# A change to a kernel

A Trainium2 kernel in raw Bass. Each change is traced through the code before it is run; then its result is given, and at the end why.

## The inputs

From the reference program:

~~~python
kernel_name = 'mk_seq_postln_d1_jaxref_r8_fe6ef7'
_drawn_inputs = setup_inputs
def setup_inputs(seed: int=0):
    np.random.seed(seed)
    _w = jnp.asarray
    def _L0_attn_setup():
        import jax, jax.numpy as jnp
        import numpy as np
        D = 128
        H = 16
        DH = D // H
        key = jax.random.key(seed)
        ks = jax.random.split(key, 7)
        s = 0.02
        return {'z': jax.random.normal(ks[0], (8, 128, D), dtype=jnp.float32), 'ln_w': jnp.ones((D,), dtype=jnp.float32), 'ln_b': jnp.zeros((D,), dtype=jnp.float32), 'W_qkv': jax.random.normal(ks[1], (D, 3 * D), dtype=jnp.float32) * s, 'b_qkv': jnp.zeros((3 * D,), dtype=jnp.float32), 'W_proj': jax.random.normal(ks[2], (D, D), dtype=jnp.float32) * s, 'b_proj': jnp.zeros((D,), dtype=jnp.float32)}
    _L0_attn_in = _L0_attn_setup()
    def _L0_ffn_setup():
        import jax, jax.numpy as jnp
        import numpy as np
        D = 128
        N_EXP = 8
        TOP_K = 1
        key = jax.random.key(seed)
        ks = jax.random.split(key, 7)
        s = 0.02
        return {'x': jax.random.normal(ks[0], (4, 256, D), jnp.float32), 'gate_w': jax.random.normal(ks[1], (D, N_EXP), jnp.float32) * s, 'gate_b': jnp.zeros((N_EXP,), jnp.float32), 'w1': jax.random.normal(ks[2], (N_EXP, D, 4 * D), jnp.float32) * s, 'b1': jnp.zeros((N_EXP, 4 * D), jnp.float32), 'w2': jax.random.normal(ks[3], (N_EXP, 4 * D, D), jnp.float32) * s, 'b2': jnp.zeros((N_EXP, D), jnp.float32)}
    _L0_ffn_in = _L0_ffn_setup()
    _d = {'L0_attn_z': _L0_attn_in['z'], 'L0_attn_ln_w': _L0_attn_in['ln_w'], 'L0_attn_ln_b': _L0_attn_in['ln_b'], 'L0_attn_W_qkv': _L0_attn_in['W_qkv'], 'L0_attn_b_qkv': _L0_attn_in['b_qkv'], 'L0_attn_W_proj': _L0_attn_in['W_proj'], 'L0_attn_b_proj': _L0_attn_in['b_proj'], 'L0_ffn_gate_w': _L0_ffn_in['gate_w'], 'L0_ffn_gate_b': _L0_ffn_in['gate_b'], 'L0_ffn_w1': _L0_ffn_in['w1'], 'L0_ffn_b1': _L0_ffn_in['b1'], 'L0_ffn_w2': _L0_ffn_in['w2'], 'L0_ffn_b2': _L0_ffn_in['b2']}
    _x0 = _d['L0_attn_z']
    _d['L0_attn_z'] = jax.random.normal(jax.random.fold_in(jax.random.key(seed), 1), (8, 512, 128), dtype=_x0.dtype)
    del _x0
    return _d
def setup_inputs(seed=0):
    import zlib
    import numpy as np
    out = dict(_drawn_inputs(seed))
    spreads = {'L0_attn_ln_w': (1.0, 0.6),
     'L0_attn_ln_b': (0.0, 0.8),
     'L0_attn_b_qkv': (0.0, 0.665),
     'L0_attn_b_proj': (0.0, 0.1),
     'L0_ffn_gate_b': (0.0, 0.5),
     'L0_ffn_b1': (0.0, 0.8),
     'L0_ffn_b2': (0.0, 0.474)}
    factors = {'L0_attn_W_qkv': 8.0,
     'L0_attn_W_proj': 4.265,
     'L0_ffn_gate_w': 3.063,
     'L0_ffn_w1': 5.991,
     'L0_ffn_w2': 5.461}
    for name, (base, spread) in spreads.items():
        noise = np.random.default_rng([zlib.crc32(name.encode()), seed]).standard_normal(out[name].shape)
        drawn = base * np.exp(spread * noise) if base else spread * noise
        out[name] = jnp.asarray(drawn.astype(out[name].dtype))
    for name, factor in factors.items():
        out[name] = (out[name] * factor).astype(out[name].dtype)
    return out
~~~

## The kernel

This version passes the check below. Parts that the changes do not touch are left out, as marked.

~~~python
import concourse.bass as bass
from concourse import mybir
from contextlib import ExitStack
F32 = mybir.dt.float32
BF16 = mybir.dt.bfloat16
I32 = mybir.dt.int32
U32 = mybir.dt.uint32
ALU = mybir.AluOpType
ACT = mybir.ActivationFunctionType
AX = mybir.AxisListType
P = 128
B, S, D = 8, 512, 128
H, DH = 16, 8
E, FF = 8, 512
QB = S // P
TILES = B * QB
GRP = 4
NG = H // GRP
UNITS = B * NG
PARTS = 3
ROWS = PARTS * PARTS * DH
KROWS = 96
HW = 32
EPS = 1e-5
SCALE = DH ** -0.5
ROW = D + 2
CAP = TILES * P + P
STEP = 4
NT = -(-(TILES + E - 1) // STEP) * STEP
FC = FF // P
PROJECT_AT = {(1, 1): 0, (1, 2): 1, (1, 3): 2, (2, 1): 3}
RESIDUAL_AT = {(1, 2): 0, (1, 3): 1, (2, 0): 2, (2, 2): 3}
FAR = 1 << 20
ROUND = 1.5 * 2.0 ** 23
def build(nc, z, ln_w, ln_b, w_qk, w_v, b_qk, b_v, w_proj, b_proj, gate_w, gate_b, w1, b1, w2, b2, out):
    ctx = ExitStack()
    with ctx:
        def sb(name, shape, dt=F32):
            return ctx.enter_context(nc.sbuf_tensor(name, shape, dt))
        def sem(name):
            return ctx.enter_context(nc.semaphore(name))
        q_parts = nc.dram_tensor("q_parts", (B, PARTS * DH, H, S), BF16).ap()
        k_parts = nc.dram_tensor("k_parts", (B, 5 * DH, H, S), BF16).ap()
        routed = nc.dram_tensor("routed", (E * CAP, ROW), F32).ap()
        ident = sb("ident", [P, P])
# ... lines 46 to 50 left out
        half = sb("half", [P, QB])
# ... lines 52 to 58 left out
        bp_sb = sb("bp_sb", [P, D])
        gw_sb = sb("gw_sb", [P, E])
        gb_sb = sb("gb_sb", [P, E])
        w1_sb = sb("w1_sb", [P, E * FF])
        w2_sb = sb("w2_sb", [P, E * FC * D])
        b1_sb = sb("b1_sb", [P, E * FF])
        b2_sb = sb("b2_sb", [P, E * D])
        x_sb = sb("x_sb", [P, TILES, D])
        v_all = sb("v_all", [P, TILES, D])
        mv = sb("mv", [P, TILES, 2])
# ... lines 69 to 71 left out
        zn = sb("zn", [P, 2, QB, D])
        znT = sb("znT", [P, 2, S])
        rest = sb("rest", [P, 2, 2, S])
# ... lines 75 to 82 left out
        probs = sb("probs", [P, 2 * GRP, S])
        oT = sb("oT", [P, NG, S])
# ... lines 85 to 92 left out
        x1T = sb("x1T", [P, S])
# ... lines 94 to 109 left out
        after, after_w = sb("after", [1, NT, E - 1]), sb("after_w", [1, NT, E - 1])
        table_f, table = sb("table_f", [1, 2, NT]), sb("table", [1, 2, NT], I32)
        limit = sb("limit", [1, 1])
        pre, hid = rest[:, 0], rest[:, 1]
        hidT = zn[:, :, :, :].rearrange("p k t d -> p k (t d)")
        rows_x = sb("rows_x", [P, STEP, D])
        rows = sb("rows", [P, STEP, ROW])
        xT = sb("xT", [P, 2, P])
        yb = oT[:, 0, :].rearrange("p (k d) -> p k d", d=D)
        res = oT[:, 1, :].rearrange("p (k d) -> p k d", d=D)
        res_number = sb("res_number", [P, STEP], I32)
        fstats = sb("fstats", [P, STEP, 6])
        fmean, fvar, frstd = (sb(n, [P, STEP]) for n in ("fmean", "fvar", "frstd"))
        final = x1T[:, :].rearrange("p (k d) -> p k d", d=D)
        out_number = sb("out_number", [P, STEP], I32)
        ps = ctx.enter_context(nc.psum_tensor("ps", [P, 8, 512], F32))
        MISC = 7
        names = """consts consts2 weights moe_weights ident_ok stat_link stat_ok ve_ok rstd_ok ones_in bv_ok
# ... lines 128 to 132 left out
            link numbers_ok route_link table_ok routed_out
            later_zn later_twice later_zb later_zT later_znT later_q later_k later_qk_copied later_hi later_rest
            later_mid later_lo later_v
            rowsx_free xT_ok xTc_ok mm1_ok add_ok gelu_ok hT_ok hTc_ok mm2_ok yb_ok res_ok fstat_ok
            fmom_link frstd_ok final_ok stored""".split()
        sm = {n: sem(n) for n in names}
        pr = {n: [sem(f"{n}{k}") for k in range(2)] for n in
              "zn_ok zT_ok znT_ok q_ok k_ok v_ok hi_ok rest_ok mid_ok lo_ok v_all_ok".split()}
        z_in = [sem(f"z_in{b}") for b in range(B)]
        rows_in = [sem(f"rows_in{k}") for k in range(STEP)]
        rowsx_in = [sem(f"rowsx_in{k}") for k in range(STEP)]
        loaded = [sem(f"unit_loaded{g}") for g in range(NG)]
        mrow_in = [sem(f"mrow_in{g}") for g in range(NG)]
        parts_out = [sem(f"parts_out{k}") for k in range(2)]
        LOAD = 16 * 7
        STORE = 16 * 3
        NP = 10
        block = ctx.enter_context(nc.Block())
        def rows_of(ob):
            return y_last if isinstance(ob, int) and ob == B - 1 else y_sb
        def heads(rows_):
            return rows_[:, :].rearrange("p (o n) -> p o n", o=1).to_broadcast([PARTS, GRP, S])
        def moments(eng, st, mean, var, sem_, before):
            sq, dif, dd, both = (mom[:, k, :] for k in range(4))
            eng.tensor_tensor(sq, st[:, :, 2], st[:, :, 5], ALU.add).then_inc(sem_, 1)
            eng.tensor_tensor(dif, st[:, :, 1], st[:, :, 4], ALU.subtract).then_inc(sem_, 1)
            eng.tensor_tensor(both, st[:, :, 1], st[:, :, 4], ALU.add).then_inc(sem_, 1)
            eng.wait_ge(sem_, before + 3)
            eng.tensor_scalar(mean, both, 0.5, None, ALU.mult).then_inc(sem_, 1)
            eng.tensor_tensor(dd, dif, dif, ALU.mult).then_inc(sem_, 1)
            eng.wait_ge(sem_, before + 5)
            eng.tensor_scalar(dd, dd, 0.25, EPS, ALU.mult, ALU.add).then_inc(sem_, 1)
            eng.wait_ge(sem_, before + 6)
            eng.tensor_scalar(sq, sq, 1.0 / D, None, ALU.mult).then_inc(sem_, 1)
            eng.wait_ge(sem_, before + 7)
            eng.tensor_tensor(var, dd, sq, ALU.add).then_inc(sem_, 1)
        MOMENTS = 8
        @block.sync
        def _(sp):
# ... lines 172 to 184 left out
            def store_parts(b, par):
                sp.dma_start(q_parts[bass.ds(b, 1)].rearrange("o (t d) h n -> (o d h) t n", t=PARTS),
                             parts[:, par, 0]).then_inc(parts_out[par], 16)
                kd = k_parts[bass.ds(b, 1)].rearrange("o (t d) h n -> (o d h) t n", t=5)
                sp.dma_start(kd[:, 0:PARTS, :], parts[:, par, 1]).then_inc(parts_out[par], 16)
                sp.dma_start(kd[:, PARTS:5, :], parts[:, par, 1, 0:2]).then_inc(parts_out[par], 16)
# ... lines 191 to 216 left out
            mrow_out(0, 0)
            def slots(b, first, last, later, stored):
                for g in range(NG):
                    s = NG * b + g
                    if not (last and g > 0):
                        if not (first and g == 0):
                            sp.wait_ge(sm["pair_ok"], 2 * QB * s)
                        if g == 1 and first:
                            load(b + 1, 0, lambda: sp.wait_ge(parts_out[1], STORE))
                        elif g == 1:
                            load(b + 1, 0, lambda: sp.wait_ge(parts_out[0], STORE * (b + 1)))
                        else:
                            load(b + (g + 3) // NG, (g + 3) % NG)
                    if not (last and g == NG - 1):
                        mrow_out(s + 1, (g + 1) % NG)
                    if g == 0 and stored:
                        sp.wait_ge(sm["later_lo"], 2 * b)
                        store_parts(b + 1, 0)
            slots(0, True, False, True, False)
            sp.dma_start(w1_sb[:, :].rearrange("p (e f) -> p e f", e=E), w1.rearrange("e d f -> d e f"))\
              .then_inc(sm["moe_weights"], 16)
            sp.dma_start(w2_sb[:, :].rearrange("p (e c d) -> p (e c) d", e=E, d=D),
                         w2.rearrange("e (c f) d -> f (e c) d", f=P)).then_inc(sm["moe_weights"], 16)
            sp.dma_start(b1_sb[:, :], row(b1)).then_inc(sm["moe_weights"], 16)
            sp.dma_start(b2_sb[:, :], row(b2)).then_inc(sm["moe_weights"], 16)
            with sp.Fori(1, B - 2) as b:
                slots(b, False, False, True, True)
            slots(B - 2, False, False, False, True)
            slots(B - 1, False, True, False, False)
            def first_row(i):
                return sp.value_load(table[0:1, 0, bass.ds(i, 1)], min_val=0, max_val=E * CAP - P)
            def load_x(i, k, at):
                sp.dma_start(rows_x[:, k, :], routed[bass.ds(at, P), 0:D]).then_inc(rowsx_in[k], 16)
            def load_rows(i, k, at):
                sp.dma_start(rows[:, k, :], routed[bass.ds(at, P), :]).then_inc(rows_in[k], 16)
            sp.wait_ge(sm["table_ok"], 1)
            sp.wait_ge(sm["routed_out"], 16 * (TILES + E))
            for k in range(STEP):
                at = first_row(k)
                load_x(k, k, at)
                load_rows(k, k, at)
            with sp.Fori(0, NT // STEP - 1) as r:
                for k in range(STEP):
                    at = first_row(STEP * (r + 1) + k)
                    sp.wait_ge(sm["xT_ok"], STEP * r + k + 1)
                    load_x(STEP * (r + 1) + k, k, at)
                    sp.wait_ge(sm["res_ok"], 2 * (STEP * r + k + 1))
                    load_rows(STEP * (r + 1) + k, k, at)
            sp.wait_ge(sm["stored"], 16 * NT)
        @block.gpsimd
        def _(pool):
            pool.memset(ident[:, :], 0.0).then_inc(sm["ident_ok"], 1)
            pool.memset(ones_b[:, :], 1.0).then_inc(sm["ident_ok"], 1)
            pool.memset(half[:, :], -0.5)
# ... lines 271 to 275 left out
            pool.wait_ge(sm["ident_ok"], 4)
            pool.tensor_copy(ident_b[:, :], ident[:, :]).then_inc(sm["ident_ok"], 1)
            def rstd_of(b):
                r = slice(QB * b, QB * (b + 1))
                pool.wait_ge(sm["stat_ok"], b + 1)
                pool.tensor_scalar(ve[:, r], mv[:, r, 1], EPS, None, ALU.add).then_inc(sm["ve_ok"], 1)
                pool.wait_ge(sm["ve_ok"], b + 1)
                pool.tensor_tensor(rstd[:, r], ve[:, r], half[:, :], ALU.pow).then_inc(sm["rstd_ok"], 1)
            rstd_of(0)
            rstd_of(1)
            for side in range(2):
                for par in range(2):
                    pool.wait_ge(pr["mid_ok"][par], side + 1)
                    pool.tensor_tensor(parts[:, par, side, 2], rest[:, par, side], parts[:, par, side, 1],
                                       ALU.subtract).then_inc(pr["lo_ok"][par], 1)
            pool.memset(token[:, :], 0.0)
            for at, pat, start, ch in ((0, [[CAP, E]], 0, 0), (E, [[-1, E]], E, 0), (2 * E, [[0, 1]], 0, 1),
# ... lines 293 to 365 left out
            def route(ob):
                PL = QB + 7
# ... lines 368 to 392 left out
            def slots(b, first, last, later):
                for g in range(NG):
                    if not (last and g == NG - 1):
                        split_maxima(NG * b + g + 1)
                    if not (first and g == 0) and not (last and g > 0):
                        pool.wait_ge(sm["pv_ok"], QB * (NG * b + g))
                        values(b if g == 0 else b + 1, (g - 1) % NG)
                    if g == 0 and b > 1:
                        route(b - 2)
                        next_numbers(b - 1)
                    if g == 1 and later:
                        later_zn(b)
                    if g == 2:
                        if not first:
                            norm_of(b - 1)
                            x1_of(b - 1)
                        if later:
                            twice(b)
                    if g == 3 and later:
                        later_rests(b)
                        later_lows(b)
# ... lines 414 to 424 left out
            for e in range(E):
                pool.indirect_dma_start(routed[:, :], bass.IndirectOffsetOnAxis(ap=pad_slot[:, e:e + 1], axis=0),
                                        pad_row[:, :], None).then_inc(sm["routed_out"], 16)
            def store(r):
                pool.wait_ge(sm["fstat_ok"], STEP * (r + 1))
                moments(pool, fstats, fmean[:, :], fvar[:, :], sm["fmom_link"], MOMENTS * r)
                pool.wait_ge(sm["fmom_link"], MOMENTS * (r + 1))
                pool.tensor_tensor(frstd[:, :], fvar[:, :], half[:, :], ALU.pow).then_inc(sm["frstd_ok"], 1)
                pool.wait_ge(sm["final_ok"], r + 1)
                for k in range(STEP):
                    pool.indirect_dma_start(
                        out[:, :], bass.IndirectOffsetOnAxis(ap=out_number[:, k:k + 1].bitcast(U32), axis=0),
                        final[:, k, :], None, bounds_check=TILES * P - 1, oob_is_err=False)\
                        .then_inc(sm["stored"], 16)
            for r in range(NT // STEP):
                store(r)
        @block.vector
        def _(dve):
            V = nc.vector
            def z_stats(b):
                dve.wait_ge(z_in[b], 16)
                for t in range(QB):
                    V.bn_stats(zstats[:, QB * b + t, :], x_sb[:, QB * b + t, :]).then_inc(sm["stat_link"], 1)
                dve.wait_ge(sm["stat_link"], QB * b + QB)
                for t in range(QB):
# ... lines 450 to 515 left out
            def over_tiles(a):
                return a.rearrange("p (o e) -> p o e", o=1).to_broadcast([P, QB, E])
            def over_experts(a):
                return a[:, :].rearrange("p (t o) -> p t o", o=1).to_broadcast([P, QB, E])
# ... lines 520 to 639 left out
            link(V.tensor_scalar(table_f[:, 0, :], table_f[:, 0, :], limit[:, :], None, ALU.min))
            V.tensor_copy(table[:, :, :], table_f[:, :, :]).then_inc(sm["table_ok"], 1)
            dve.wait_ge(sm["table_ok"], 1)
            dve.wait_ge(sm["moe_weights"], 64)
            def add_bias(i, k):
                e = dve.value_load(table[0:1, 1, bass.ds(i, 1)], min_val=0, max_val=E - 1)
                dve.wait_ge(sm["mm1_ok"], i + 1)
                if not (isinstance(i, int) and i < 2):
                    dve.wait_ge(sm["gelu_ok"], i - 1)
                V.tensor_tensor(pre[:, k % 2, :], ps[:, 1 + k % 2, :], b1_sb[:, bass.ds(e * FF, FF)], ALU.add)\
                 .then_inc(sm["add_ok"], 1)
            def combine(i, k, r):
                e = dve.value_load(table[0:1, 1, bass.ds(i, 1)], min_val=0, max_val=E - 1)
                dve.wait_ge(rows_in[k], 16 * (r + 1))
                dve.wait_ge(sm["mm2_ok"], i + 1)
                V.tensor_tensor(yb[:, k, :], ps[:, 4 + k % 2, 0:D], b2_sb[:, bass.ds(e * D, D)], ALU.add)\
                 .then_inc(sm["yb_ok"], 1)
                V.tensor_copy(res_number[:, k:k + 1], rows[:, k, D + 1:ROW].bitcast(I32)).then_inc(sm["res_ok"], 1)
                dve.wait_ge(sm["yb_ok"], i + 1)
                V.scalar_tensor_tensor(out=res[:, k, :], in0=yb[:, k, :], scalar=rows[:, k, D:D + 1],
                                       in1=rows[:, k, 0:D], op0=ALU.mult, op1=ALU.add).then_inc(sm["res_ok"], 1)
                dve.wait_ge(sm["res_ok"], 2 * i + 2)
                V.bn_stats(fstats[:, k, :], res[:, k, :]).then_inc(sm["fstat_ok"], 1)
            def finish(r):
                dve.wait_ge(sm["frstd_ok"], r + 1)
                if not (isinstance(r, int) and r == 0):
                    dve.wait_ge(sm["stored"], 16 * STEP * r)
                V.tensor_copy(out_number[:, :], res_number[:, :])
                for k in range(STEP):
                    last = V.tensor_scalar(final[:, k, :], res[:, k, :], fmean[:, k:k + 1], frstd[:, k:k + 1],
                                           ALU.subtract, ALU.mult)
                last.then_inc(sm["final_ok"], 1)
            def steps(r, first, last):
                for k in range(STEP):
                    i = STEP * r + k
                    if k == 1 and not first:
                        finish(r - 1)
                        dve.wait_ge(sm["final_ok"], r)
                    if k > 0:
                        combine(i - 1, k - 1, r)
                    elif not first:
                        combine(i - 1, STEP - 1, r - 1)
                    if not (last and k >= STEP - 2):
                        add_bias(i + 2, (k + 2) % STEP)
            add_bias(0, 0)
            add_bias(1, 1)
            steps(0, True, False)
            with dve.Fori(1, NT // STEP - 1) as r:
                steps(r, False, False)
            steps(NT // STEP - 1, False, True)
            combine(NT - 1, STEP - 1, NT // STEP - 1)
            finish(NT // STEP - 1)
        @block.scalar
        def _(act):
            A = nc.scalar
            act.wait_ge(sm["weights"], 16 * NP)
            for par in range(2):
                act.wait_ge(pr["zT_ok"][par], 1)
                A.activation(znT[:, par, :], ps[:, par, :], ACT.Identity, bias=ln_bc[:, 0:1],
                             scale=ln_wc[:, 0:1]).then_inc(pr["znT_ok"][par], 1)
            for side, name in ((0, "q_ok"), (1, "k_ok")):
                for par in range(2):
                    act.wait_ge(pr[name][par], 1)
                    A.activation(parts[:, par, side, 0], ps[:, 2 + 2 * side + par, :], ACT.Identity,
                                 bias=b_qkc[:, side:side + 1]).then_inc(pr["hi_ok"][par], 1)
                for par in range(2):
                    act.wait_ge(pr["rest_ok"][par], side + 1)
                    A.activation(parts[:, par, side, 1], rest[:, par, side], ACT.Copy)\
                     .then_inc(pr["mid_ok"][par], 1)
            for par in range(2):
                act.wait_ge(pr["v_ok"][par], 1)
                A.activation(v_all[:, QB * par:QB * (par + 1), :].rearrange("p c d -> p (c d)"),
                             ps[:, 6 + par, :], ACT.Copy).then_inc(pr["v_all_ok"][par], 1)
            def exps(s, kc, jp):
                n = 2 * QB * s + 2 * kc + jp
                act.wait_ge(sm["pair_ok"], n + 1)
                if not (isinstance(s, int) and s == 0 and kc < 2):
                    act.wait_ge(sm["pv_ok"], QB * s + kc - 1)
# ... lines 718 to 760 left out
            def slots(b, first, last, later):
                for g in range(NG):
                    s = NG * b + g
                    for kc in range(QB):
                        if kc == 1 and not (last and g == NG - 1):
                            act.wait_ge(mrow_in[g], 48 * (b + 1))
                            copy_mrow(s + 1)
                        exps(s, kc, 0)
                        exps(s, kc, 1)
                        if kc == 0 and not (first and g == 0):
                            copy_pv(s - 1, (g - 1) % NG, None if first else b)
                        if not first:
                            if (g, kc) in PROJECT_AT:
                                copy_oT(b - 1, PROJECT_AT[g, kc])
                            if (g, kc) == (3, 1):
                                copy_x1T(b - 1)
                            if (g, kc) == (3, 3):
                                gate_exp(b - 1)
                        if later:
                            if (g, kc) == (2, 2):
                                later_znT(b)
                            if (g, kc) == (2, 3):
                                later_copy(b, 0, first)
                            if (g, kc) == (3, 0):
                                later_copy(b, 1, first)
                            if (g, kc) == (3, 1):
                                later_his(b)
                            if (g, kc) == (3, 2):
                                later_values(b)
                            if (g, kc) == (3, 3):
                                later_mids(b)
# ... lines 792 to 801 left out
            gate_exp(B - 1)
            def copy_xT(i, k):
                act.wait_ge(sm["xT_ok"], i + 1)
                if not (isinstance(i, int) and i < 2):
                    act.wait_ge(sm["mm1_ok"], i - 1)
                A.activation(xT[:, k % 2, :], ps[:, 0, 0:P], ACT.Copy).then_inc(sm["xTc_ok"], 1)
            def gelu(i, k):
                act.wait_ge(sm["add_ok"], i + 1)
                if not (isinstance(i, int) and i < 2):
                    act.wait_ge(sm["hT_ok"], i - 1)
                A.activation(hid[:, k % 2, :], pre[:, k % 2, :], ACT.Gelu).then_inc(sm["gelu_ok"], 1)
            def copy_hT(i, k):
                act.wait_ge(sm["hT_ok"], i + 1)
                if not (isinstance(i, int) and i < 2):
                    act.wait_ge(sm["mm2_ok"], i - 1)
                A.activation(hidT[:, k % 2, :], ps[:, 3, :], ACT.Copy).then_inc(sm["hTc_ok"], 1)
            def steps(r, last):
                for k in range(STEP):
                    i = STEP * r + k
                    if not (last and k == STEP - 1):
                        gelu(i + 1, (k + 1) % STEP)
                    copy_hT(i, k)
                    if not (last and k >= STEP - 3):
                        copy_xT(i + 3, (k + 3) % STEP)
            for i in range(3):
                copy_xT(i, i)
            gelu(0, 0)
            steps(0, False)
            with act.Fori(1, NT // STEP - 1) as r:
                steps(r, False)
            steps(NT // STEP - 1, True)
        @block.tensor
        def _(pe):
            T = nc.tensor
# ... lines 836 to 1007 left out
            def slots(b, first, last, later):
                for g in range(NG):
                    s = NG * b + g
                    pe.wait_ge(mrow_in[g], 48 * (b + 1))
                    more = not (last and g >= 2)
                    if more:
                        pe.wait_ge(loaded[(g + 2) % NG], LOAD * (b + (g + 2) // NG + 1))
                    def ahead(kc, qb):
                        if more:
                            maximum_scores(s + 2, (g + 2) % NG, kc, qb)
                    for kc in range(QB):
                        ahead(kc, 0)
                        scores(s, g, kc, 0)
                        scores(s, g, kc, 1)
                        ahead(kc, 1)
                        scores(s, g, kc, 2)
                        scores(s, g, kc, 3)
                        ahead(kc, 2)
                        before_pv(b, g, kc, first, last, later)
                        if kc > 0:
                            pv(s, g, kc - 1)
                        elif not (first and g == 0):
                            pv(s - 1, (g - 1) % NG, QB - 1)
                        ahead(kc, 3)
                        after_pv(b, g, kc, first, last, later)
# ... lines 1033 to 1048 left out
            for qb in range(QB):
                to_channels(ob, qb)
                project(ob, qb)
            pe.wait_ge(sm["y_ok"], TILES)
            x1_transposes(ob)
            gate_logits(ob)
            expert_ranks(ob)
            pe.wait_ge(sm["table_ok"], 1)
            pe.wait_ge(sm["moe_weights"], 64)
            def expert_of(i):
                return pe.value_load(table[0:1, 1, bass.ds(i, 1)], min_val=0, max_val=E - 1)
            def transpose_rows(i, k, r):
                pe.wait_ge(rowsx_in[k], 16 * (r + 1))
                if not (isinstance(i, int) and i == 0):
                    pe.wait_ge(sm["xTc_ok"], i)
                T.transpose(ps[:, 0, 0:P], rows_x[:, k, :], ident[:, :]).then_inc(sm["xT_ok"], 1)
            def up(i, k, e):
                pe.wait_ge(sm["xTc_ok"], i + 1)
                if not (isinstance(i, int) and i < 2):
                    pe.wait_ge(sm["add_ok"], i - 1)
                T.matmul(ps[:, 1 + k % 2, :], xT[:, k % 2, :], w1_sb[:, bass.ds(e * FF, FF)],
                         start=True, stop=True).then_inc(sm["mm1_ok"], 1)
            def transpose_hidden(i, k):
                pe.wait_ge(sm["gelu_ok"], i + 1)
                if not (isinstance(i, int) and i == 0):
                    pe.wait_ge(sm["hTc_ok"], i)
                for c in range(FC):
                    last = T.transpose(ps[:, 3, P * c:P * (c + 1)], hid[:, k % 2, P * c:P * (c + 1)],
                                       ident[:, :])
                last.then_inc(sm["hT_ok"], 1)
            def down(i, k, e):
                pe.wait_ge(sm["hTc_ok"], i + 1)
                if not (isinstance(i, int) and i < 2):
                    pe.wait_ge(sm["yb_ok"], i - 1)
                for c in range(FC):
                    last = T.matmul(ps[:, 4 + k % 2, 0:D], hidT[:, k % 2, P * c:P * (c + 1)],
                                    w2_sb[:, bass.ds(e * (FC * D) + c * D, D)],
                                    start=(c == 0), stop=(c == FC - 1))
                last.then_inc(sm["mm2_ok"], 1)
            def steps(r, last):
                for k in range(STEP):
                    i = STEP * r + k
                    e_down = expert_of(i)
                    if not (last and k >= STEP - 2):
                        e_up = expert_of(i + 2)
                    transpose_hidden(i, k)
                    if not (last and k >= STEP - 2):
                        up(i + 2, (k + 2) % STEP, e_up)
                    if not (last and k >= STEP - 3):
                        transpose_rows(i + 3, (k + 3) % STEP, r + (k + 3) // STEP)
                    down(i, k, e_down)
            transpose_rows(0, 0, 0)
            transpose_rows(1, 1, 0)
            up(0, 0, expert_of(0))
            up(1, 1, expert_of(1))
            transpose_rows(2, 2, 0)
            steps(0, False)
            with pe.Fori(1, NT // STEP - 1) as r:
                steps(r, False)
            steps(NT // STEP - 1, True)
_INS = ["z", "ln_w", "ln_b", "w_qk", "w_v", "b_qk", "b_v", "w_proj", "b_proj", "gate_w", "gate_b",
        "w1", "b1", "w2", "b2"]
def kernel(**inputs):
    import numpy as np
    import concourse.bacc as bacc
    from concourse.bass_utils import run_bass_kernel_spmd
    def given(name):
        return np.asarray(inputs[name])
    z = given("L0_attn_z")
    w_qkv, b_qkv = given("L0_attn_W_qkv"), given("L0_attn_b_qkv")
    by_channel = np.arange(D).reshape(H, DH).T.ravel()
    qk = np.concatenate([by_channel, D + by_channel])
    arrays = {
        "z": z.reshape(B * S, D), "ln_w": given("L0_attn_ln_w"), "ln_b": given("L0_attn_ln_b"),
        "w_qk": w_qkv[:, qk], "w_v": w_qkv[:, 2 * D:], "b_qk": b_qkv[qk], "b_v": b_qkv[2 * D:],
        "w_proj": given("L0_attn_W_proj"), "b_proj": given("L0_attn_b_proj"),
        "gate_w": given("L0_ffn_gate_w"), "gate_b": given("L0_ffn_gate_b"),
        "w1": given("L0_ffn_w1"), "b1": given("L0_ffn_b1").reshape(E * FF),
        "w2": given("L0_ffn_w2"), "b2": given("L0_ffn_b2").reshape(E * D),
    }
    arrays = {n: np.ascontiguousarray(arrays[n]) for n in _INS}
    nc = bacc.Bacc("TRN2", target_bir_lowering=False, num_devices=1)
    args = [nc.dram_tensor(n, arrays[n].shape, mybir.dt.from_np(arrays[n].dtype), kind="ExternalInput").ap()
            for n in _INS]
    out = nc.dram_tensor("out", (B * S, D), F32, kind="ExternalOutput").ap()
    build(nc, *args, out)
    r = run_bass_kernel_spmd(nc, [arrays], core_ids=[0])
    return r.results[0]["out"].reshape(B, S, D)
~~~

## The check

Each version is built for the chip and then run in the instruction-level simulator with its race detector on. The run must end, and the outputs must be finite and agree with the reference within bounds. A version can fail by a data race, a semaphore race, a deadlock, NaN or inf, wrong values, a read of memory that it has not written, or a refusal by the build. The simulator fills memory that was never written with NaN and refuses most reads of bytes that still belong to an earlier tile. The race detector takes semaphore waits and drains, with what follows from them, as order. Queue order serves between TensorE's matmuls and transposes, except in the row-tile case below; on another engine it does not order a compute instruction's write after an earlier compute instruction's read, whatever the distance. It also counts as data races, when nothing orders them, two engines on one PSUM bank and 32-partition quadrant, reads included; two matmuls from different row tiles of one tiling mode into one bank and quadrant; and two Pool instructions in which different Q7 cores both read or both write the same 16 partitions, the cores being counted from each operand's start partition. A wait on an engine's compute instruction covers its earlier compute instructions. Most reads of SBUF or PSUM bytes last written under another tensor's name are refused, padding included.

## Change 1, to the kernel above

~~~diff
--- before.py
+++ after.py
@@ -25,14 +25,19 @@
 SCALE = DH ** -0.5
 ROW = D + 2
 CAP = TILES * P + P
-STEP = 4
+STEP = 8
 NT = -(-(TILES + E - 1) // STEP) * STEP
+GROUP = 4
 FC = FF // P
+B1 = FF
+B2 = B1 + FC
+WCOLS = B2 + D
 PROJECT_AT = {(1, 1): 0, (1, 2): 1, (1, 3): 2, (2, 1): 3}
 RESIDUAL_AT = {(1, 2): 0, (1, 3): 1, (2, 0): 2, (2, 2): 3}
 FAR = 1 << 20
+IN_RANGE = "the table is made of these values"
 ROUND = 1.5 * 2.0 ** 23
-def build(nc, z, ln_w, ln_b, w_qk, w_v, b_qk, b_v, w_proj, b_proj, gate_w, gate_b, w1, b1, w2, b2, out):
+def build(nc, z, ln_w, ln_b, w_qk, w_v, b_qk, b_v, w_proj, b_proj, gate_w, gate_b, w1, b1t, w2, b2, out):
     ctx = ExitStack()
     with ctx:
         def sb(name, shape, dt=F32):
@@ -59,10 +64,8 @@
         bp_sb = sb("bp_sb", [P, D])
         gw_sb = sb("gw_sb", [P, E])
         gb_sb = sb("gb_sb", [P, E])
-        w1_sb = sb("w1_sb", [P, E * FF])
+        w1_sb = sb("w1_sb", [P, E * WCOLS])
         w2_sb = sb("w2_sb", [P, E * FC * D])
-        b1_sb = sb("b1_sb", [P, E * FF])
-        b2_sb = sb("b2_sb", [P, E * D])
         x_sb = sb("x_sb", [P, TILES, D])
         v_all = sb("v_all", [P, TILES, D])
         mv = sb("mv", [P, TILES, 2])
@@ -110,18 +113,17 @@
         after, after_w = sb("after", [1, NT, E - 1]), sb("after_w", [1, NT, E - 1])
         table_f, table = sb("table_f", [1, 2, NT]), sb("table", [1, 2, NT], I32)
         limit = sb("limit", [1, 1])
-        pre, hid = rest[:, 0], rest[:, 1]
-        hidT = zn[:, :, :, :].rearrange("p k t d -> p k (t d)")
-        rows_x = sb("rows_x", [P, STEP, D])
-        rows = sb("rows", [P, STEP, ROW])
-        xT = sb("xT", [P, 2, P])
-        yb = oT[:, 0, :].rearrange("p (k d) -> p k d", d=D)
-        res = oT[:, 1, :].rearrange("p (k d) -> p k d", d=D)
-        res_number = sb("res_number", [P, STEP], I32)
-        fstats = sb("fstats", [P, STEP, 6])
-        fmean, fvar, frstd = (sb(n, [P, STEP]) for n in ("fmean", "fvar", "frstd"))
-        final = x1T[:, :].rearrange("p (k d) -> p k d", d=D)
-        out_number = sb("out_number", [P, STEP], I32)
+        spare = probs[:, :, :].rearrange("p k n -> p (k n)")
+        chosen = spare[:, 0:GROUP * WCOLS].rearrange("p (k c) -> p k c", c=WCOLS)
+        rows = spare[:, GROUP * WCOLS:GROUP * WCOLS + STEP * ROW].rearrange("p (k r) -> p k r", r=ROW)
+        hidT = rest[:, 0]
+        xT = rest[:, 1, 0, 0:2 * P].rearrange("p (k n) -> p k n", n=P)
+        yb = rest[:, 1, 1, 0:2 * D].rearrange("p (k d) -> p k d", d=D)
+        res = oT[:, 0:2].rearrange("p h (k d) -> p h k d", d=D)
+        final = oT[:, 2:4].rearrange("p h (k d) -> p h k d", d=D)
+        fstats = sb("fstats", [P, 2, GROUP, 6])
+        fmean, fvar, frstd, fshift = (sb(n, [P, GROUP]) for n in ("fmean", "fvar", "frstd", "fshift"))
+        out_number = sb("out_number", [P, 2, GROUP], I32)
         ps = ctx.enter_context(nc.psum_tensor("ps", [P, 8, 512], F32))
         MISC = 7
         names = """consts consts2 weights moe_weights ident_ok stat_link stat_ok ve_ok rstd_ok ones_in bv_ok
@@ -133,17 +135,17 @@
             link numbers_ok route_link table_ok routed_out
             later_zn later_twice later_zb later_zT later_znT later_q later_k later_qk_copied later_hi later_rest
             later_mid later_lo later_v
-            rowsx_free xT_ok xTc_ok mm1_ok add_ok gelu_ok hT_ok hTc_ok mm2_ok yb_ok res_ok fstat_ok
-            fmom_link frstd_ok final_ok stored""".split()
+            chosen_ok xT_ok xTc_ok mm1_ok gelu_ok mm2_ok yb_ok res_ok fstat_ok
+            fmom_link frstd_ok final_ok""".split()
         sm = {n: sem(n) for n in names}
         pr = {n: [sem(f"{n}{k}") for k in range(2)] for n in
               "zn_ok zT_ok znT_ok q_ok k_ok v_ok hi_ok rest_ok mid_ok lo_ok v_all_ok".split()}
         z_in = [sem(f"z_in{b}") for b in range(B)]
         rows_in = [sem(f"rows_in{k}") for k in range(STEP)]
-        rowsx_in = [sem(f"rowsx_in{k}") for k in range(STEP)]
         loaded = [sem(f"unit_loaded{g}") for g in range(NG)]
         mrow_in = [sem(f"mrow_in{g}") for g in range(NG)]
         parts_out = [sem(f"parts_out{k}") for k in range(2)]
+        stored = [sem(f"stored{h}") for h in range(2)]
         LOAD = 16 * 7
         STORE = 16 * 3
         NP = 10
@@ -233,36 +235,34 @@
                         sp.wait_ge(sm["later_lo"], 2 * b)
                         store_parts(b + 1, 0)
             slots(0, True, False, True, False)
-            sp.dma_start(w1_sb[:, :].rearrange("p (e f) -> p e f", e=E), w1.rearrange("e d f -> d e f"))\
+            w1e = w1_sb[:, :].rearrange("p (e c) -> p e c", e=E)
+            sp.dma_start(w1e[:, :, 0:FF], w1.rearrange("e d f -> d e f"))\
               .then_inc(sm["moe_weights"], 16)
             sp.dma_start(w2_sb[:, :].rearrange("p (e c d) -> p (e c) d", e=E, d=D),
                          w2.rearrange("e (c f) d -> f (e c) d", f=P)).then_inc(sm["moe_weights"], 16)
-            sp.dma_start(b1_sb[:, :], row(b1)).then_inc(sm["moe_weights"], 16)
-            sp.dma_start(b2_sb[:, :], row(b2)).then_inc(sm["moe_weights"], 16)
+            sp.dma_start(w1e[:, :, B1:B2], b1t).then_inc(sm["moe_weights"], 16)
+            sp.dma_start(w1e[:, :, B2:WCOLS], b2.rearrange("(o e) d -> o e d", o=1).to_broadcast([P, E, D]))\
+              .then_inc(sm["moe_weights"], 16)
             with sp.Fori(1, B - 2) as b:
                 slots(b, False, False, True, True)
             slots(B - 2, False, False, False, True)
             slots(B - 1, False, True, False, False)
             def first_row(i):
-                return sp.value_load(table[0:1, 0, bass.ds(i, 1)], min_val=0, max_val=E * CAP - P)
-            def load_x(i, k, at):
-                sp.dma_start(rows_x[:, k, :], routed[bass.ds(at, P), 0:D]).then_inc(rowsx_in[k], 16)
-            def load_rows(i, k, at):
+                return nc.values_load(table[0:1, 0, bass.ds(i, 1)], engines=(mybir.EngineType.SP,), min_val=0,
+                                      max_val=E * CAP - P, skip_runtime_bounds_check_because=IN_RANGE)
+            def load_rows(k, at):
                 sp.dma_start(rows[:, k, :], routed[bass.ds(at, P), :]).then_inc(rows_in[k], 16)
             sp.wait_ge(sm["table_ok"], 1)
             sp.wait_ge(sm["routed_out"], 16 * (TILES + E))
             for k in range(STEP):
-                at = first_row(k)
-                load_x(k, k, at)
-                load_rows(k, k, at)
+                load_rows(k, first_row(k))
             with sp.Fori(0, NT // STEP - 1) as r:
                 for k in range(STEP):
                     at = first_row(STEP * (r + 1) + k)
-                    sp.wait_ge(sm["xT_ok"], STEP * r + k + 1)
-                    load_x(STEP * (r + 1) + k, k, at)
-                    sp.wait_ge(sm["res_ok"], 2 * (STEP * r + k + 1))
-                    load_rows(STEP * (r + 1) + k, k, at)
-            sp.wait_ge(sm["stored"], 16 * NT)
+                    sp.wait_ge(sm["fstat_ok"], STEP * r + k + 1)
+                    load_rows(k, at)
+            for h in range(2):
+                sp.wait_ge(stored[h], 16 * NT // 2)
         @block.gpsimd
         def _(pool):
             pool.memset(ident[:, :], 0.0).then_inc(sm["ident_ok"], 1)
@@ -425,19 +425,24 @@
             for e in range(E):
                 pool.indirect_dma_start(routed[:, :], bass.IndirectOffsetOnAxis(ap=pad_slot[:, e:e + 1], axis=0),
                                         pad_row[:, :], None).then_inc(sm["routed_out"], 16)
-            def store(r):
-                pool.wait_ge(sm["fstat_ok"], STEP * (r + 1))
-                moments(pool, fstats, fmean[:, :], fvar[:, :], sm["fmom_link"], MOMENTS * r)
-                pool.wait_ge(sm["fmom_link"], MOMENTS * (r + 1))
-                pool.tensor_tensor(frstd[:, :], fvar[:, :], half[:, :], ALU.pow).then_inc(sm["frstd_ok"], 1)
-                pool.wait_ge(sm["final_ok"], r + 1)
-                for k in range(STEP):
+            def store(n):
+                h = n % 2
+                pool.wait_ge(sm["fstat_ok"], GROUP * (n + 1))
+                moments(pool, fstats[:, h], fmean[:, :], fvar[:, :], sm["fmom_link"], (MOMENTS + 2) * n)
+                pool.wait_ge(sm["fmom_link"], (MOMENTS + 2) * n + MOMENTS)
+                pool.tensor_tensor(frstd[:, :], fvar[:, :], half[:, :], ALU.pow).then_inc(sm["fmom_link"], 1)
+                pool.wait_ge(sm["fmom_link"], (MOMENTS + 2) * n + MOMENTS + 1)
+                pool.tensor_tensor(fshift[:, :], fmean[:, :], frstd[:, :], ALU.mult).then_inc(sm["fmom_link"], 1)
+                pool.wait_ge(sm["fmom_link"], (MOMENTS + 2) * (n + 1))
+                pool.tensor_scalar(fshift[:, :], fshift[:, :], -1.0, None, ALU.mult).then_inc(sm["frstd_ok"], 1)
+                pool.wait_ge(sm["final_ok"], n + 1)
+                for k in range(GROUP):
                     pool.indirect_dma_start(
-                        out[:, :], bass.IndirectOffsetOnAxis(ap=out_number[:, k:k + 1].bitcast(U32), axis=0),
-                        final[:, k, :], None, bounds_check=TILES * P - 1, oob_is_err=False)\
-                        .then_inc(sm["stored"], 16)
-            for r in range(NT // STEP):
-                store(r)
+                        out[:, :], bass.IndirectOffsetOnAxis(ap=out_number[:, h, k:k + 1].bitcast(U32), axis=0),
+                        final[:, h, k, :], None, bounds_check=TILES * P - 1, oob_is_err=False)\
+                        .then_inc(stored[h], 16)
+            for n in range(NT // GROUP):
+                store(n)
         @block.vector
         def _(dve):
             V = nc.vector
@@ -641,54 +646,47 @@
             V.tensor_copy(table[:, :, :], table_f[:, :, :]).then_inc(sm["table_ok"], 1)
             dve.wait_ge(sm["table_ok"], 1)
             dve.wait_ge(sm["moe_weights"], 64)
-            def add_bias(i, k):
-                e = dve.value_load(table[0:1, 1, bass.ds(i, 1)], min_val=0, max_val=E - 1)
-                dve.wait_ge(sm["mm1_ok"], i + 1)
-                if not (isinstance(i, int) and i < 2):
-                    dve.wait_ge(sm["gelu_ok"], i - 1)
-                V.tensor_tensor(pre[:, k % 2, :], ps[:, 1 + k % 2, :], b1_sb[:, bass.ds(e * FF, FF)], ALU.add)\
-                 .then_inc(sm["add_ok"], 1)
-            def combine(i, k, r):
-                e = dve.value_load(table[0:1, 1, bass.ds(i, 1)], min_val=0, max_val=E - 1)
+            def choose(i, k):
+                e = nc.values_load(table[0:1, 1, bass.ds(i, 1)], engines=(mybir.EngineType.DVE,), min_val=0,
+                                   max_val=E - 1, skip_runtime_bounds_check_because=IN_RANGE)
+                if not (isinstance(i, int) and i < GROUP):
+                    dve.wait_ge(sm["gelu_ok"], i - GROUP + 1)
+                    dve.wait_ge(sm["yb_ok"], i - GROUP + 1)
+                V.tensor_copy(chosen[:, k % GROUP, :], w1_sb[:, bass.ds(e * WCOLS, WCOLS)])\
+                 .then_inc(sm["chosen_ok"], 1)
+            def add_bias(i, k, r):
                 dve.wait_ge(rows_in[k], 16 * (r + 1))
                 dve.wait_ge(sm["mm2_ok"], i + 1)
-                V.tensor_tensor(yb[:, k, :], ps[:, 4 + k % 2, 0:D], b2_sb[:, bass.ds(e * D, D)], ALU.add)\
+                V.tensor_tensor(yb[:, k % 2, :], ps[:, 4 + k % 2, 0:D], chosen[:, k % GROUP, B2:WCOLS], ALU.add)\
                  .then_inc(sm["yb_ok"], 1)
-                V.tensor_copy(res_number[:, k:k + 1], rows[:, k, D + 1:ROW].bitcast(I32)).then_inc(sm["res_ok"], 1)
+            def combine(i, k, r):
+                h, c = k // GROUP, k % GROUP
+                if c == 0 and not (isinstance(r, int) and r == 0):
+                    dve.wait_ge(stored[h], 16 * GROUP * r)
                 dve.wait_ge(sm["yb_ok"], i + 1)
-                V.scalar_tensor_tensor(out=res[:, k, :], in0=yb[:, k, :], scalar=rows[:, k, D:D + 1],
+                V.scalar_tensor_tensor(out=res[:, h, c, :], in0=yb[:, k % 2, :], scalar=rows[:, k, D:D + 1],
                                        in1=rows[:, k, 0:D], op0=ALU.mult, op1=ALU.add).then_inc(sm["res_ok"], 1)
-                dve.wait_ge(sm["res_ok"], 2 * i + 2)
-                V.bn_stats(fstats[:, k, :], res[:, k, :]).then_inc(sm["fstat_ok"], 1)
-            def finish(r):
-                dve.wait_ge(sm["frstd_ok"], r + 1)
-                if not (isinstance(r, int) and r == 0):
-                    dve.wait_ge(sm["stored"], 16 * STEP * r)
-                V.tensor_copy(out_number[:, :], res_number[:, :])
-                for k in range(STEP):
-                    last = V.tensor_scalar(final[:, k, :], res[:, k, :], fmean[:, k:k + 1], frstd[:, k:k + 1],
-                                           ALU.subtract, ALU.mult)
-                last.then_inc(sm["final_ok"], 1)
+                V.tensor_copy(out_number[:, h, c:c + 1], rows[:, k, D + 1:ROW].bitcast(I32))
+                dve.wait_ge(sm["res_ok"], i + 1)
+                V.bn_stats(fstats[:, h, c, :], res[:, h, c, :]).then_inc(sm["fstat_ok"], 1)
             def steps(r, first, last):
                 for k in range(STEP):
                     i = STEP * r + k
-                    if k == 1 and not first:
-                        finish(r - 1)
-                        dve.wait_ge(sm["final_ok"], r)
-                    if k > 0:
-                        combine(i - 1, k - 1, r)
-                    elif not first:
-                        combine(i - 1, STEP - 1, r - 1)
+                    before = (i - 1, (k - 1) % STEP, r if k > 0 else r - 1)
+                    if not (first and k == 0):
+                        add_bias(*before)
                     if not (last and k >= STEP - 2):
-                        add_bias(i + 2, (k + 2) % STEP)
-            add_bias(0, 0)
-            add_bias(1, 1)
+                        choose(i + 2, (k + 2) % STEP)
+                    if not (first and k == 0):
+                        combine(*before)
+            choose(0, 0)
+            choose(1, 1)
             steps(0, True, False)
             with dve.Fori(1, NT // STEP - 1) as r:
                 steps(r, False, False)
             steps(NT // STEP - 1, False, True)
+            add_bias(NT - 1, STEP - 1, NT // STEP - 1)
             combine(NT - 1, STEP - 1, NT // STEP - 1)
-            finish(NT // STEP - 1)
         @block.scalar
         def _(act):
             A = nc.scalar
@@ -806,30 +804,37 @@
                     act.wait_ge(sm["mm1_ok"], i - 1)
                 A.activation(xT[:, k % 2, :], ps[:, 0, 0:P], ACT.Copy).then_inc(sm["xTc_ok"], 1)
             def gelu(i, k):
-                act.wait_ge(sm["add_ok"], i + 1)
-                if not (isinstance(i, int) and i < 2):
-                    act.wait_ge(sm["hT_ok"], i - 1)
-                A.activation(hid[:, k % 2, :], pre[:, k % 2, :], ACT.Gelu).then_inc(sm["gelu_ok"], 1)
-            def copy_hT(i, k):
-                act.wait_ge(sm["hT_ok"], i + 1)
+                act.wait_ge(sm["mm1_ok"], i + 1)
                 if not (isinstance(i, int) and i < 2):
                     act.wait_ge(sm["mm2_ok"], i - 1)
-                A.activation(hidT[:, k % 2, :], ps[:, 3, :], ACT.Copy).then_inc(sm["hTc_ok"], 1)
-            def steps(r, last):
+                for c in range(FC):
+                    last = A.activation(hidT[:, k % 2, P * c:P * (c + 1)], ps[:, 1 + k % 2, P * c:P * (c + 1)],
+                                        ACT.Gelu, bias=chosen[:, k % GROUP, B1 + c:B1 + c + 1])
+                last.then_inc(sm["gelu_ok"], 1)
+            def finish(n, h):
+                act.wait_ge(sm["frstd_ok"], n + 1)
+                for k in range(GROUP):
+                    last = A.activation(final[:, h, k, :], res[:, h, k, :], ACT.Identity,
+                                        scale=frstd[:, k:k + 1], bias=fshift[:, k:k + 1])
+                last.then_inc(sm["final_ok"], 1)
+            def steps(r, first, last):
                 for k in range(STEP):
                     i = STEP * r + k
+                    if not (last and k >= STEP - 2):
+                        copy_xT(i + 2, (k + 2) % STEP)
                     if not (last and k == STEP - 1):
                         gelu(i + 1, (k + 1) % STEP)
-                    copy_hT(i, k)
-                    if not (last and k >= STEP - 3):
-                        copy_xT(i + 3, (k + 3) % STEP)
-            for i in range(3):
-                copy_xT(i, i)
+                    if k % GROUP == GROUP - 1 and not (first and k < GROUP):
+                        n = (STEP // GROUP) * r + k // GROUP - 1
+                        finish(n, (k // GROUP - 1) % 2)
+            copy_xT(0, 0)
+            copy_xT(1, 1)
             gelu(0, 0)
-            steps(0, False)
+            steps(0, True, False)
             with act.Fori(1, NT // STEP - 1) as r:
-                steps(r, False)
-            steps(NT // STEP - 1, True)
+                steps(r, False, False)
+            steps(NT // STEP - 1, False, True)
+            finish(NT // GROUP - 1, 1)
         @block.tensor
         def _(pe):
             T = nc.tensor
@@ -1056,28 +1061,24 @@
             pe.wait_ge(sm["table_ok"], 1)
             pe.wait_ge(sm["moe_weights"], 64)
             def expert_of(i):
-                return pe.value_load(table[0:1, 1, bass.ds(i, 1)], min_val=0, max_val=E - 1)
+                return nc.values_load(table[0:1, 1, bass.ds(i, 1)], engines=(mybir.EngineType.PE,), min_val=0,
+                                      max_val=E - 1, skip_runtime_bounds_check_because=IN_RANGE)
             def transpose_rows(i, k, r):
-                pe.wait_ge(rowsx_in[k], 16 * (r + 1))
+                pe.wait_ge(rows_in[k], 16 * (r + 1))
                 if not (isinstance(i, int) and i == 0):
                     pe.wait_ge(sm["xTc_ok"], i)
-                T.transpose(ps[:, 0, 0:P], rows_x[:, k, :], ident[:, :]).then_inc(sm["xT_ok"], 1)
-            def up(i, k, e):
+                T.transpose(ps[:, 0, 0:P], rows[:, k, 0:D], ident[:, :]).then_inc(sm["xT_ok"], 1)
+            def up(i, k):
                 pe.wait_ge(sm["xTc_ok"], i + 1)
+                pe.wait_ge(sm["chosen_ok"], i + 1)
                 if not (isinstance(i, int) and i < 2):
-                    pe.wait_ge(sm["add_ok"], i - 1)
-                T.matmul(ps[:, 1 + k % 2, :], xT[:, k % 2, :], w1_sb[:, bass.ds(e * FF, FF)],
-                         start=True, stop=True).then_inc(sm["mm1_ok"], 1)
-            def transpose_hidden(i, k):
+                    pe.wait_ge(sm["gelu_ok"], i - 1)
+                for c in range(FC):
+                    last = T.matmul(ps[:, 1 + k % 2, P * c:P * (c + 1)], chosen[:, k % GROUP, P * c:P * (c + 1)],
+                                    xT[:, k % 2, :], start=True, stop=True)
+                last.then_inc(sm["mm1_ok"], 1)
+            def down(i, k, e):
                 pe.wait_ge(sm["gelu_ok"], i + 1)
-                if not (isinstance(i, int) and i == 0):
-                    pe.wait_ge(sm["hTc_ok"], i)
-                for c in range(FC):
-                    last = T.transpose(ps[:, 3, P * c:P * (c + 1)], hid[:, k % 2, P * c:P * (c + 1)],
-                                       ident[:, :])
-                last.then_inc(sm["hT_ok"], 1)
-            def down(i, k, e):
-                pe.wait_ge(sm["hTc_ok"], i + 1)
                 if not (isinstance(i, int) and i < 2):
                     pe.wait_ge(sm["yb_ok"], i - 1)
                 for c in range(FC):
@@ -1088,26 +1089,21 @@
             def steps(r, last):
                 for k in range(STEP):
                     i = STEP * r + k
-                    e_down = expert_of(i)
+                    e = expert_of(i)
                     if not (last and k >= STEP - 2):
-                        e_up = expert_of(i + 2)
-                    transpose_hidden(i, k)
-                    if not (last and k >= STEP - 2):
-                        up(i + 2, (k + 2) % STEP, e_up)
-                    if not (last and k >= STEP - 3):
-                        transpose_rows(i + 3, (k + 3) % STEP, r + (k + 3) // STEP)
-                    down(i, k, e_down)
+                        transpose_rows(i + 2, (k + 2) % STEP, r + (k + 2) // STEP)
+                    if not (last and k == STEP - 1):
+                        up(i + 1, (k + 1) % STEP)
+                    down(i, k, e)
             transpose_rows(0, 0, 0)
             transpose_rows(1, 1, 0)
-            up(0, 0, expert_of(0))
-            up(1, 1, expert_of(1))
-            transpose_rows(2, 2, 0)
+            up(0, 0)
             steps(0, False)
             with pe.Fori(1, NT // STEP - 1) as r:
                 steps(r, False)
             steps(NT // STEP - 1, True)
 _INS = ["z", "ln_w", "ln_b", "w_qk", "w_v", "b_qk", "b_v", "w_proj", "b_proj", "gate_w", "gate_b",
-        "w1", "b1", "w2", "b2"]
+        "w1", "b1t", "w2", "b2"]
 def kernel(**inputs):
     import numpy as np
     import concourse.bacc as bacc
@@ -1123,8 +1119,8 @@
         "w_qk": w_qkv[:, qk], "w_v": w_qkv[:, 2 * D:], "b_qk": b_qkv[qk], "b_v": b_qkv[2 * D:],
         "w_proj": given("L0_attn_W_proj"), "b_proj": given("L0_attn_b_proj"),
         "gate_w": given("L0_ffn_gate_w"), "gate_b": given("L0_ffn_gate_b"),
-        "w1": given("L0_ffn_w1"), "b1": given("L0_ffn_b1").reshape(E * FF),
-        "w2": given("L0_ffn_w2"), "b2": given("L0_ffn_b2").reshape(E * D),
+        "w1": given("L0_ffn_w1"), "b1t": given("L0_ffn_b1").reshape(E, FC, P).transpose(2, 0, 1),
+        "w2": given("L0_ffn_w2"), "b2": given("L0_ffn_b2"),
     }
     arrays = {n: np.ascontiguousarray(arrays[n]) for n in _INS}
     nc = bacc.Bacc("TRN2", target_bir_lowering=False, num_devices=1)
~~~

### Trace

1. Hunks in order.
- Constants: `STEP` 4→8, `GROUP` = 4, `WCOLS` = 512+4+128 = 644.
- Buffers: `w1_sb` grows to E*644 columns and `b1_sb`, `b2_sb` go. `chosen` and `rows` become views of `probs`; `hidT`, `xT`, `yb` of `rest`; `res`, `final` of `oT`. `fstats` and `out_number` gain a half; `fshift` is new.
- Semaphores: `rowsx_free`, `add_ok`, `hT_ok`, `hTc_ok`, `rowsx_in`, `stored` go; `chosen_ok` and `stored[0..1]` come; `rows_in` becomes eight.
- SP: weights into packed columns; one row load per tile, freed by `fstat_ok`.
- Pool: `store(n)` per four tiles, with the shift.
- DVE: `choose`, `add_bias`, `combine`.
- ACT: `gelu` with bias from PSUM, and `finish`.
- PE: `up` in four transposed pieces, no hidden transpose, banks 0, 1, 2, 4, 5.
- Host: `b1t`, and `b2` as [E, D].

2. Sizes. TILES = 32, so 39 rounds up to NT = 40 under both STEP values; `after` and `table` keep their shapes. There are 5 rounds and 10 groups. In `probs`, 8*512 = 4096 floats; `chosen` takes 4*644 = 2576 and `rows` 8*130 = 1040, total 3616. `w1_sb` plus biases shrinks from 36864 to 20608 bytes per partition, so space falls.

3. Are all 644 columns written? `w1e[:, :, 0:FF]`, `B1:B2` (4) and `B2:WCOLS` (128) cover 0..643 for each expert, with 4*16 = 64 increments. DVE and PE both wait for 64. `b1t` is [P, E, FC] with b1t[p,e,c] = b1[e, 128c+p], matching its destination. `b2` broadcasts as [P, E, D]. The largest start, 7*644, ends at 5152, the tensor's end.

4. Does the arithmetic survive? `up` has lhsT = w1 columns [d, 128 f] and rhs = xT [d, tokens], giving [f, tokens]. The PSUM page of the Trainium skill says a first matmul clears bits over the whole bank, not data. Each of the four pieces is a single-matmul group on its own columns, so nothing accumulates wrongly. `gelu` adds a per-partition bias `B1 + c`, which is b1 for that f. `down` uses hidT as lhsT, giving [tokens, D], and b2 lies along the free axis in every partition. `finish` computes res*frstd + (-mean*frstd), the same layer norm.

5. Old contents of the reused buffers. `choose` writes `probs` after DVE passes `table_ok`; that table comes after the last block's routing, and PE issues its pv reads before `gate_logits(ob)` and `expert_ranks(ob)`. Those bodies are left out. SP's row loads wait `table_ok` and `routed_out`. ACT's first write to `rest` (`copy_xT`) waits `xT_ok`, which follows `rows_in`, hence `table_ok`. `final` in oT[:,2:4] is written after `frstd_ok`, later still. Every view keeps its tensor's name, and each new field is written before it is read.

6. PE, ACT and DVE counts, i = 0, 1, then 8, then 39. `copy_xT(0)`, `copy_xT(1)` need only transposes. `up(0)` needs `xTc_ok` 1 and `chosen_ok` 1; `choose(0)` and `choose(1)` have no waits. At PE step 8: transpose 10 waits `xTc_ok` 10 (copy 9, ACT step 7); `up(9)` waits `gelu_ok` 8, freeing bank 1+9%2 from gelu 7; `down(8)` waits `yb_ok` 7, freeing bank 4 from tile 6. The last transpose is 39 at i = 37, the last `up` is 39 at i = 38. PSUM banks are handed over by semaphore in each case, so PE and its readers never meet on a bank.

7. Is a `chosen` slot overwritten early? `choose(4)` waits `gelu_ok` 1 and `yb_ok` 1. Gelu 0 follows mm1 of tile 0, so PE's and ACT's reads ended; `yb_ok` covers DVE's own b2 read. `choose(10)` waits for 7 on each, tile 6. ACT's bias read has no `chosen_ok` wait, but `mm1_ok` follows PE's `chosen_ok` wait.

8. Same-engine reuse on DVE. `yb` slot k%2 is rewritten by `add_bias(i+2)`; `combine(i)` already waited `res_ok` i+1, which covers the read. `add_bias` to its reader is closed by `yb_ok` i+1. The `out_number` copy has no increment, but the following `bn_stats` increments `fstat_ok`, and a wait on that covers earlier DVE work.

9. Row slots. Reload of slot k waits `fstat_ok` 8r+k+1. That `bn_stats` follows DVE's reads of the row and, through mm2, PE's transpose. `first_row` reaches index 8*4+7 = 39. Only one load per `rows_in[k]` is in flight, and waits are 16*(r+1), so no other increment can fill them.

10. Groups. `store(n)` waits `fstat_ok` 4(n+1). `moments` makes 8 link increments from 10n; the power waits 10n+8 and gives the 9th, the product waits 9 more than 10n and gives the 10th, and the negation waits 10(n+1), then raises `frstd_ok`. That matches `(MOMENTS + 2)`. `half` is [P, 4] = GROUP. ACT's `frstd` and `fshift` reads finish before `final_ok` n+1, for which Pool waits before the next group's writes.

11. Could `res`, `final`, `fstats` or `out_number` of half h be overwritten early? At c = 0 with r > 0, DVE waits `stored[h]` ≥ 64r: every earlier group of that half is stored. Four DMAs share the semaphore, yet the total is awaited, and none of the next group can start before this passes. ACT's `final` write follows through `fstat_ok` and `frstd_ok`. At k = 0 `before` carries r-1, but with c = 3, so no wait is taken.

12. Does that wait close a cycle? `finish` runs at k = 7 with n = 2r and at k = 3 with n = 2r-1: 0 at i = 7, 1 at i = 11, 2 at i = 15, up to 8 at i = 39, then `finish(9, 1)`. DVE's combine of tile 8 waits for group 0; ACT reaches `finish(0)` after copy_xT(9) and gelu 8, which need rows 9 (tile 1 done) and chosen 8 (chosen at step 6). Combine of tile 12 waits for group 1; ACT reaches it at i = 11 after copy_xT(13) and gelu 12, which need tile 5 done and `choose(12)` at step 10, and mm2 of tile 10. All precede the wait. No cycle.

13. Final wait. Each half has 5 groups of 4 DMAs: 320 = `16 * NT // 2`. Semaphores total two fewer than before.

14. Operand rules. ACT reads PSUM with SBUF pointer bias; DVE's `add_bias` takes one PSUM input; Pool touches SBUF only. `out_number` holds integers up to FAR = 2^20, exact below the skill's 2^24 limit. `nc.values_load` with its reason argument is a builder call whose acceptance the printed lines do not show; nothing printed contradicts it.

15. No fault was found. The riskiest new access is the rewriting of half h of `res`, `final` and `out_number`; `dve.wait_ge(stored[h], 16 * GROUP * r)` closes it. The forecast is a pass, with the loading call and the unseen bodies as the remaining doubt.

Verdict before the run: it passes the check (chance of passing: 87 in 100).

### Result

The version passed the check.

## Why change 1 passed

A near version failed with a semaphore race:

~~~text
SemaphoreRace: Pool (I-1911) increments semaphore 185:stored from 512 to 528 and is not ordered after DVE (I-3584)'s wait for it >= 512, which can be met by Pool (I-1879) (incremented it to 464), Pool (I-1882) (incremented it to 480), Pool (I-1885) (incremented it to 496), Pool (I-1888) (incremented it to 512) and also by Pool (I-1882) (incremented it to 480), Pool (I-1885) (incremented it to 496), Pool (I-1888) (incremented it to 512) and this update: on hardware the wait may pass after either.
~~~

From that version to this one:

~~~diff
--- before.py
+++ after.py
@@ -137,5 +137,5 @@
             later_mid later_lo later_v
             chosen_ok xT_ok xTc_ok mm1_ok gelu_ok mm2_ok yb_ok res_ok fstat_ok
-            fmom_link frstd_ok final_ok stored""".split()
+            fmom_link frstd_ok final_ok""".split()
         sm = {n: sem(n) for n in names}
         pr = {n: [sem(f"{n}{k}") for k in range(2)] for n in
@@ -146,4 +146,5 @@
         mrow_in = [sem(f"mrow_in{g}") for g in range(NG)]
         parts_out = [sem(f"parts_out{k}") for k in range(2)]
+        stored = [sem(f"stored{h}") for h in range(2)]
         LOAD = 16 * 7
         STORE = 16 * 3
@@ -261,5 +262,6 @@
                     sp.wait_ge(sm["fstat_ok"], STEP * r + k + 1)
                     load_rows(k, at)
-            sp.wait_ge(sm["stored"], 16 * NT)
+            for h in range(2):
+                sp.wait_ge(stored[h], 16 * NT // 2)
         @block.gpsimd
         def _(pool):
@@ -439,5 +441,5 @@
                         out[:, :], bass.IndirectOffsetOnAxis(ap=out_number[:, h, k:k + 1].bitcast(U32), axis=0),
                         final[:, h, k, :], None, bounds_check=TILES * P - 1, oob_is_err=False)\
-                        .then_inc(sm["stored"], 16)
+                        .then_inc(stored[h], 16)
             for n in range(NT // GROUP):
                 store(n)
@@ -661,6 +663,5 @@
                 h, c = k // GROUP, k % GROUP
                 if c == 0 and not (isinstance(r, int) and r == 0):
-                    n = (STEP // GROUP) * r + h
-                    dve.wait_ge(sm["stored"], 16 * GROUP * (n - 1))
+                    dve.wait_ge(stored[h], 16 * GROUP * r)
                 dve.wait_ge(sm["yb_ok"], i + 1)
                 V.scalar_tensor_tensor(out=res[:, h, c, :], in0=yb[:, k % 2, :], scalar=rows[:, k, D:D + 1],
~~~

The likeliest break was reuse of a half of `final` and `out_number` while its indirect stores still read it. `dve.wait_ge(stored[h], 16 * GROUP * r)` holds that off: at `c == 0` DVE demands 64r, the full total of the r earlier groups of half `h`. The next group of that half needs `fstat_ok` from tiles that DVE combines only after this wait, so no later increment of `stored[h]` can help to meet it.

The near version had one `stored` and waited for `16 * GROUP * (n - 1)`. For n = 9 that is 512: groups 0 to 7. Group 8 lies in the other half and may already be storing; Pool waits `final_ok`, not the landing of group 7. The message shows this. I-1879, I-1882, I-1885 and I-1888 take the count from 448 to 512 and are likely group 7's stores; I-1911, likely group 8's first, could replace I-1879. DVE could then overwrite half 1, for instance `out_number`, under a store in flight (not run).

The message decides the rule: a wait must not be satisfiable with the help of an increment that is ordered neither after the wait nor after the increments it counts. The Trainium skill's DMA page agrees: DMAs in flight on one semaphore can fill each other's count, so each in-flight slot needs its own. A simulator pass does not settle the chip.

The trace in hindsight. The forecast was right. Step 11 decided it: it found the `stored[h]` total of 64r, and that the next group of that half cannot start before the wait passes. The near version's single count could also be raised by group 8, of the other half. Step 12's trips recount correctly: `finish` takes n = 0, 1, 2 at i = 7, 11, 15, and the tile 12 wait is preceded by all it needs. Step 13's 320 and two fewer semaphores also hold.

Step 5 rested partly on left-out bodies for the old readers of `probs` and `oT`, and step 14 on the unprinted source of `out_number` and on the builder's acceptance of `nc.values_load`; the pass settles these for the build and the simulator only.

To carry over. When output buffers become two halves with stores of both in flight, check for each reuse wait whether the other half's increments can help to reach its threshold while ordered neither after the wait nor after the increments it counts; a semaphore per half, waited at that half's full total, prevents it here.
